# A change to a kernel

A Trainium2 kernel in raw Bass. Each change is traced through the code before it is run; then its result is given, and at the end why.

## The inputs

The reference program's inputs, by name, type and shape:

~~~text
L0_attn_x: float32 [4, 512, 128]
L0_attn_norm_w: float32 [128]
L0_attn_Wq: float32 [128, 128]
L0_attn_Wk: float32 [128, 128]
L0_attn_Wv: float32 [128, 128]
L0_attn_Wbeta: float32 [8, 128]
L0_attn_bbeta: float32 [8]
L0_attn_Wig: float32 [8, 128]
L0_attn_big: float32 [8]
L0_attn_Wog: float32 [8, 128]
L0_attn_bog: float32 [8]
L0_attn_Wout: float32 [128, 128]
L0_attn_bout: float32 [128]
L0_ffn_weight: float32 [128, 128]
L0_ffn_aux_weight1: float32 [128, 128]
L0_ffn_aux_weight2: float32 [128, 128]
L0_ffn_bias: float32 [128]
L1_attn_weight: float32 [2048, 128]
L1_ffn_router_w: float32 [128, 8]
L1_ffn_router_b: float32 [8]
L1_ffn_w1: float32 [8, 128, 512]
L1_ffn_b1: float32 [8, 512]
L1_ffn_w2: float32 [8, 512, 128]
L1_ffn_b2: float32 [8, 128]
L1_ffn_game_emb: float32 [8, 128]
L2_attn_w_qkv: float32 [128, 384]
L2_attn_wo: float32 [128, 128]
L2_attn_lambda_q1: float32 [8]
L2_attn_lambda_q2: float32 [8]
L2_attn_lambda_k1: float32 [8]
L2_attn_lambda_k2: float32 [8]
L2_attn_norm_w: float32 [16, 8]
L2_ffn_router_w: float32 [8, 128]
L2_ffn_w1: float32 [8, 128, 512]
L2_ffn_w2: float32 [8, 512, 128]
L3_attn_Wq: float32 [128, 128]
L3_attn_Wk: float32 [128, 128]
L3_attn_Wv: float32 [128, 128]
L3_attn_norm_w: float32 [8, 16]
L3_attn_Wo: float32 [128, 128]
L3_attn_bo: float32 [128]
L3_attn_diff_weight: float32 []
L3_ffn_gate_w: float32 [128, 8]
L3_ffn_w1: float32 [8, 128, 64]
L3_ffn_w2: float32 [8, 64, 128]
L3_ffn_w3: float32 [8, 128, 64]
~~~

## The kernel

This version passes the check below. Parts that the changes do not touch are left out, as marked.

~~~python
from contextlib import ExitStack
import numpy as np
import concourse.bass as bass
from concourse import mybir
F32 = mybir.dt.float32
I32 = mybir.dt.int32
U32 = mybir.dt.uint32
BF16 = mybir.dt.bfloat16
ALU = mybir.AluOpType
ACT = mybir.ActivationFunctionType
AX = mybir.AxisListType.X
P = 128
B, L, C = 4, 512, 128
NT = B * L // P
TB = L // P
LN_EPS = 1e-5
E = 8
HI = 512
IT = HI // P
# ... lines 20 to 28 left out
        self.sem = ctx.enter_context(nc.semaphore(name))
        self.start = 0
    def at(self, n):
        return n + self.start
# ... lines 33 to 35 left out
    def passed(self, n):
        self.start += n
class Chain:
    def __init__(self, eng, signal, base=0):
        self.eng, self.counted, self.base, self.n = eng, signal, base, 0
    def link(self, ins):
        self.n += 1
        ins.then_inc(self.counted.sem, 1)
# ... lines 44 to 96 left out
class Kernel:
    def __init__(self, nc, ctx, a, out):
# ... lines 99 to 102 left out
        sb = self.sb
        self.X = sb("X", [P, NT, C])
        self.N = sb("N", [P, NT, C])
        self.nT = sb("nT", [P, NT * P])
        self.ident = sb("ident", [P, P])
# ... lines 108 to 111 left out
        self.psum = ctx.enter_context(nc.psum_tensor("psum", [P, 8, 512], F32))
        self.banks = [self.psum[:, i, :] for i in range(8)]
# ... lines 114 to 127 left out
        self.f3d = sb("f3d", [P, IT, P])
        self.f3sel = sb("f3sel", [3 * E, IT * P])
        self.f3asked = self.f3kept = False
        self.CENTRE = sb("CENTRE", [P, P])
        self.ahead = {n: self.semaphore_of(f"ahead_{n}") for n in "turned columns".split()}
        self.ahead["scored"] = self.semaphore_of("route_scored")
        names = "fresh stats moments variance root shift rows rows_act turned ready".split()
        self.norm = {n: self.semaphore_of(f"norm_{n}") for n in names}
    def sb(self, name, shape, dt=F32, ctx=None):
        return (ctx or self.ctx).enter_context(self.nc.sbuf_tensor(name, shape, dt))
# ... lines 138 to 144 left out
    def semaphore_of(self, name):
        if name not in self.named:
            self.named[name] = Signal(self.nc, self.ctx, name)
        return self.named[name]
    def load(self):
# ... lines 150 to 153 left out
        with nc.Block() as block:
            @block.sync
            def _(sp):
                for b in range(B):
                    sp.dma_start(self.X[:, b * TB:(b + 1) * TB, :], a["x"][:, b * TB:(b + 1) * TB, :]
                                 ).then_inc(loaded[b].sem, 16)
                sp.dma_start(self.ident[:], a["ident"]).then_inc(consts.sem, 16)
# ... lines 161 to 181 left out
            def _(dve):
# ... lines 183 to 186 left out
                dve.tensor_copy(self.identb[:], self.ident[:])
                dve.tensor_scalar(self.CENTRE[:], self.ident[:], -1.0 / C, None, ALU.add).then_inc(centre.sem, 1)
# ... lines 189 to 197 left out
    def store_batch(self, sp, b):
        t = slice(b * TB, (b + 1) * TB)
        sp.dma_start(self.out[:, t, :], self.X[:, t, :]).then_inc(self.semaphore_of("stored").sem, 16)
    def store(self):
        stored = self.semaphore_of("stored")
        with self.nc.Block() as block:
            @block.sync
            def _(sp):
                sp.dma_start(self.out, self.X[:]).then_inc(stored.sem, 16)
                sp.wait_ge(stored.sem, 16)
    def moments(self, dve, b):
        S = self.norm
        for t in range(b * TB, (b + 1) * TB):
            last = dve.bn_stats(self.stats[:, t, :], self.X[:, t, :])
# ... lines 212 to 215 left out
        S = self.norm
# ... lines 217 to 221 left out
        S = self.norm
# ... lines 223 to 228 left out
    def parts_of(self, kind):
        if kind not in self.parts:
            self.parts[kind] = self.nc.dram_tensor(f"parts{kind}", (2, B, 8, P, L), BF16).ap()
# ... lines 232 to 244 left out
    def score_ahead(self, pe, done=None):
        if not self.routes:
            return
        S, banks = self.ahead, self.banks
# ... lines 249 to 254 left out
        for b in range(B):
# ... lines 256 to 259 left out
            for j in range(TB):
                last = pe.transpose(banks[b % 2][:, j * P:(j + 1) * P], self.X[:, b * TB + j, :], self.ident[:])
            last.then_inc(S["turned"].sem, 1)
# ... lines 263 to 265 left out
    def take_ahead(self, act, b):
        if not self.routes:
            return
        S = self.ahead
        act.wait_ge(S["turned"].sem, S["turned"].at(b + 1))
        act.activation(self.nT[:, b * L:(b + 1) * L], self.banks[b % 2], ACT.Copy).then_inc(S["columns"].sem, 1)
    def ahead_passed(self):
        if self.routes:
            self.ahead["turned"].passed(B)
            self.ahead["columns"].passed(B)
    def norm_scale(self, dve):
        S, rs = self.norm, self.rs
# ... lines 278 to 282 left out
    def norm_all_rows(self, act):
        S, rs = self.norm, self.rs
        self.norm_root(act)
        act.wait_ge(S["shift"].sem, S["shift"].at(1))
        for b in range(B):
            for t in range(b * TB, (b + 1) * TB):
                last = act.activation(self.N[:, t, :], self.X[:, t, :], ACT.Identity, bias=rs[:, 3, t:t + 1],
# ... lines 290 to 292 left out
        S = self.norm
# ... lines 294 to 296 left out
    def norm_rows(self, dve):
        S, rs = self.norm, self.rs
# ... lines 299 to 301 left out
        for b in range(B):
            for t in range(b * TB, (b + 1) * TB - (1 if b else 0)):
                ins = dve.tensor_scalar(self.N[:, t, :], self.X[:, t, :], self.mv[:, t, 0:1], rs[:, 2, t:t + 1],
                                        ALU.subtract, ALU.mult)
            ins.then_inc(S["rows"].sem, 1)
# ... lines 307 to 311 left out
    def norm_last_row(self, act, b):
        S, rs = self.norm, self.rs
        act.wait_ge(S["shift"].sem, S["shift"].at(1))
        t = (b + 1) * TB - 1
        act.activation(self.N[:, t, :], self.X[:, t, :], ACT.Identity, bias=rs[:, 3, t:t + 1], scale=rs[:, 2, t:t + 1]
                       ).then_inc(S["rows_act"].sem, 1)
    def norm_take(self, act, b):
        S = self.norm
        act.wait_ge(S["turned"].sem, S["turned"].at(b + 1))
# ... lines 321 to 327 left out
    def norm_turn(self, pe, b):
        S = self.norm
        self.norm_rows_done(pe, b)
        for j in range(TB):
            last = pe.transpose(self.banks[b][:, j * P:(j + 1) * P], self.N[:, b * TB + j, :], self.ident[:])
        last.then_inc(S["turned"].sem, 1)
    def norm_rows_done(self, eng, b):
        S = self.norm
# ... lines 336 to 340 left out
    def norm_passed(self):
        S = self.norm
        for n in ("variance", "root", "shift"):
            S[n].passed(1)
        for n in ("rows", "turned", "ready"):
            S[n].passed(B)
        S["rows_act"].passed(B - 1)
    def ffn0(self):
# ... lines 349 to 368 left out
        w, banks, X = self.f0w, self.banks, self.X
        fresh = self.norm["fresh"]
        with nc.Block() as block:
# ... lines 372 to 396 left out
            def _(dve):
# ... lines 398 to 408 left out
                for b in range(B):
                    dve.wait_ge(tanhed.sem, tanhed.at(b + 1))
                    s = slice(b * TB, (b + 1) * TB)
                    dve.scalar_tensor_tensor(out=X[:, s, :], in0=y[:, s, :], scalar=0.5, in1=X[:, s, :],
# ... lines 413 to 449 left out
    def gla(self):
        nc, a, X, nT, banks, psum = self.nc, self.a, self.X, self.nT, self.banks, self.psum
        stage = ExitStack()
        def sb(name, shape, dt=F32):
            return self.sb(f"g_{name}", shape, dt, stage)
# ... lines 455 to 478 left out
        HS = sb("HS", [P, 2, P])
# ... lines 480 to 500 left out
        S = {n: self.semaphore_of(f"gla_{n}") for n in names + loop_names}
        with nc.Block() as block:
# ... lines 503 to 521 left out
            def _(pe):
# ... lines 523 to 539 left out
                pe.matmul(banks[4][:, 0:P], LO[:], self.ident[:], start=False, stop=True).then_inc(S["sums"].sem, 1)
            @block.scalar
            def _(act):
# ... lines 543 to 547 left out
                act.activation(Z[:, 3], Z[:, 3], ACT.Ln, bias=1.0).then_inc(S["exps"].sem, 1)
# ... lines 549 to 556 left out
            def _(dve):
# ... lines 558 to 562 left out
                dve.tensor_tensor(X[:], X[:], BO[:].unsqueeze(1).broadcast_to([P, NT, C]), ALU.add)
# ... lines 564 to 609 left out
        def per_head(ap, it, w):
            return ap[:, bass.ds(it.tile, 1)].rearrange("p o h -> p (o h)").unsqueeze(2).broadcast_to([P, NH0, w])
        end = Item(TB - 1, B - 1)
        with nc.Block() as block:
# ... lines 614 to 620 left out
            def _(pool):
                def stage_tile(it):
                    need(pool, "proj", it, -1)
                    pool.tensor_copy(HS[:, it.p, :], nT[:, bass.ds(it.column, P)]).then_inc(S["tile"].sem, 1)
# ... lines 625 to 643 left out
            def _(pe):
                def project(it):
                    need(pe, "tile", it, 1)
                    need(pe, "vv", it, 0)
                    pe.matmul(banks[0][:, 0:W3], HS[:, it.p, :], WA[:, 0:W3], start=True, stop=True
# ... lines 649 to 657 left out
                def sums_of(it):
                    return CT[:, bass.ds(it.tile, 1), :].rearrange("r o t -> r (o t)")
                def turn(it):
                    need(pe, "rot", it, 1)
                    need(pe, "eft", it, 0)
                    for s in range(2):
                        pe.transpose(banks[3][:, s * P:(s + 1) * P], QK[:, it.b, s * P:(s + 1) * P], self.ident[:])
                    pe.matmul(banks[3][:, 2 * P:3 * P], SEL[:], sums_of(it), start=True, stop=True
                              ).then_inc(S["qkT"].sem, 1)
# ... lines 667 to 696 left out
                def step(c, b, first, last):
                    old, now, nxt, new = (Item(c, b, off, first, last) for off in (-1, 0, 1, 2))
                    sim(now)
                    if nxt.real:
                        turn(nxt)
# ... lines 702 to 712 left out
                turn(Item(0, 0))
# ... lines 714 to 718 left out
            def _(act):
                act.preload_act_table(ACT.Exp)
                def decay(it):
                    need(act, "expo", it, 1)
                    need(act, "attn", it, -3)
                    for h in range(NH0):
                        last = act.activation(D[:, it.b, h * P:(h + 1) * P], banks[1 + h // 4][:, h % 4 * P:(h % 4 + 1) * P],
                                              ACT.Exp, bias=NCUM[:, bass.ds(it.tile, 1), h].rearrange("p o -> p o"))
# ... lines 727 to 749 left out
            def _(dve):
                def early(it):
# ... lines 752 to 755 left out
                    angles = bass.ds(it.angles, 2 * C)
# ... lines 757 to 778 left out
                def state(it):
                    need(dve, "masked", it, 1)
                    dve.scalar_tensor_tensor(out=M[:, it.b, :], in0=M[:, it.b, :], scalar=MD[:, bass.ds(it.tile, 1)],
                                             in1=UM[:], op0=ALU.mult, op1=ALU.add).then_inc(S["state"].sem, 1)
                def residual(it):
                    need(dve, "outp", it, 1)
                    xt = X[:, bass.ds(it.tile, 1)].rearrange("p o c -> p (o c)")
                    dve.tensor_tensor(xt, banks[6][:, C:2 * C], xt, ALU.add).then_inc(S["x"].sem, 1)
# ... lines 787 to 814 left out
        written.passed(16)
        landed.passed(48)
    def moe(self, kind):
        nc, a, X, N, nT, rt, banks = self.nc, self.a, self.X, self.N, self.nT, self.rt, self.banks
# ... lines 819 to 825 stand in the diff
        fixed = sb("fixed", [P, FIXED[kind]])
        UPTO = sb("UPTO", [P, P])
        UPTOB = sb("UPTOB", [P, P], BF16)
# ... lines 829 to 842 left out
        PSUM = sb("PSUM", [P, M])
        PI = sb("PI", [P, 3, M], I32)
        PF = sb("PF", [P, 2, M])
        EQ = sb("EQ", [P, M, R], BF16)
        RHS = sb("RHS", [P, M, 2, R], BF16)
        OHS = sb("OHS", [P, M, P], BF16)
        LOW = sb("LOW", [P, R])
        SLOT = sb("SLOT", [P, 3, R])
        ROWS = sb("ROWS", [P, 2, R], I32)
        AFTER = sb("AFTER", [P, 2, R, E])
        EID = sb("EID", [P, R])
        EIDI = sb("EIDI", [P, R], I32)
# ... lines 855 to 863 stand in the diff
        YB = [N[:]] + ([] if one else [sb("YB", [P, NT, C])[:]])
        aux = [(fixed[:], f"fixed{kind}"), (UPTO[:], "upto")]
        if one:
            b1 = sb("b1", [P, E, IT])
            b2 = sb("b2", [P, NT * P])
            game = sb("game", [P, E])
            TB1 = sb("TB1", [P, R, IT, E])
            B1 = sb("B1", [P, R, IT])
            TG = sb("TG", [P, R, E])
            GAME = sb("GAME", [P, 2, R])
            OHT = sb("OHT", [P, P])
            aux += [(b1[:], "b1"), (b2[:], "b2"), (game[:], "game")]
        small = self.semaphore_of("stage_load")
        rows_dram = self.dram("rows", ((1 + NT) * P, C))
        y_dram = self.dram(f"y{kind}", ((1 + M + R) * P, C))
# ... lines 879 to 882 left out
        names = ("chosen ranked placed spread inverted indexed experts tabled turned xt up gelu "
                 "down y chosen_t bias added mixed weighed constants").split()
        S = {n: self.semaphore_of(f"moe_{n}") for n in names}
# ... lines 886 to 893 stand in the diff
        at = 0
        const = {}
        for name, n in (("over", 16), ("tri", E * E), ("cols", P), ("tile", M), ("row", 1), ("spare", R), ("slots", R)):
            const[name] = fixed[:, at:at + n]
# ... lines 898 to 903 stand in the diff
                load(sp)
                for b in range(B):
                    sp.wait_ge(self.norm["rows"].sem, self.norm["rows"].at(b + 1))
# ... lines 907 to 910 left out
                for e in range(E):
                    sp.dma_start(DOWN[:, e, :], w[e, :, HI:2 * HI]).then_inc(resident.sem, 16)
# ... lines 913 to 915 left out
                for r in range(R):
                    e = sp.value_load(EIDI[0:1, r:r + 1], min_val=0, max_val=E - 1)
                    if r >= DEEP:
# ... lines 919 to 926 stand in the diff
                        sp.dma_start(YB[k][:, b * TB:(b + 1) * TB, :],
                                     y_dram[m * P:(m + TB) * P].rearrange("(t p) c -> p t c", p=P)
                                     ).then_inc(back[b].sem, 16)
            @block.gpsimd
            def _(pool):
                pool.memset(ONESB[:], 1.0)
                pool.memset(RESET[:, :, 1:M], 1.0)
                pool.memset(RESET[:, :, 0:1], 0.0).then_inc(S["constants"].sem, 1)
                pool.wait_ge(small.sem, small.at(16 * len(aux)))
                pool.tensor_scalar(UPTOB[:], UPTO[:], 1.0, None, ALU.subtract).then_inc(S["constants"].sem, 1)
# ... lines 937 to 949 stand in the diff
                pool.wait_ge(S["indexed"].sem, S["indexed"].at(1))
                for r in range(AHEAD):
                    gather(r)
                for r in range(R):
                    scatter(r)
                    if r + AHEAD < R:
                        gather(r + AHEAD)
# ... lines 957 to 974 stand in the diff
                def down(r, e):
                    if r == 0:
                        pe.wait_ge(resident.sem, resident.at(16 * E))
                    pe.wait_ge(S["gelu"].sem, S["gelu"].at(r + 1))
# ... lines 979 to 993 stand in the diff
                        pe.matmul(banks[bank], self.identb[:], OHS[:, 0:4, :].rearrange("p m t -> p (m t)"),
                                  start=True, stop=True)
                pe.wait_ge(S["constants"].sem, S["constants"].at(2))
# ... lines 997 to 1001 left out
                if one:
# ... lines 1003 to 1005 left out
                for m in range(M):
                    pe.wait_ge(S["spread"].sem, S["spread"].at(m + 1))
                    last = pe.matmul(banks[2][:, 0:2 * R], OHS[:, m, :], RHS[:, m].rearrange("p a r -> p (a r)"),
                                     start=(m == 0), stop=(m == M - 1))
                last.then_inc(S["inverted"].sem, 1)
                pe.wait_ge(S["experts"].sem, S["experts"].at(1))
                of = expert(0)
# ... lines 1013 to 1032 stand in the diff
                self.score_ahead(pe, fresh)
            @block.scalar
            def _(act):
                best = rt[:, 2]
                self.norm_all_rows(act)
                if not one:
# ... lines 1039 to 1041 left out
                    act.activation(best[:, :, 1], best[:, :, 0], ACT.Exp).then_inc(S["powered"].sem, 1)
                else:
                    act.wait_ge(S["chosen_t"].sem, S["chosen_t"].at(1))
                    act.activation(OHT[:], banks[7][:, 0:P], ACT.Copy).then_inc(S["chosen_t"].sem, 1)
# ... lines 1046 to 1061 stand in the diff
                    for b in range(B):
                        act.wait_ge(back[b].sem, back[b].at(32))
                        if b == 0:
                            act.wait_ge(S["weighed"].sem, S["weighed"].at(1))
# ... lines 1066 to 1075 left out
            def _(dve):
# ... lines 1077 to 1093 left out
                if one:
# ... lines 1095 to 1105 left out
                if not one:
# ... lines 1107 to 1129 left out
                ch.link(dve.tensor_tensor(EQ[:], PF[:, 0].unsqueeze(2).broadcast_to([P, M, R]),
                                          const["slots"].unsqueeze(1).broadcast_to([P, M, R]), ALU.is_equal))
                dve.tensor_tensor(RHS[:, :, 0, :], EQ[:], const["tile"].unsqueeze(2).broadcast_to([P, M, R]), ALU.mult)
# ... lines 1133 to 1138 left out
                ch.link(dve.tensor_copy(LOW[:], banks[2][:, R:2 * R]))
                ch.link(dve.scalar_tensor_tensor(out=d, in0=banks[2][:, 0:R], scalar=float(P), in1=LOW[:], op0=ALU.mult,
# ... lines 1141 to 1149 left out
                if not one:
# ... lines 1151 to 1160 left out
                if one:
# ... lines 1162 to 1166 left out
                    ch.link(dve.tensor_tensor(TB1[:], is_of.unsqueeze(2).broadcast_to([P, R, IT, E]),
                                              b1[:].rearrange("p e n -> p n e").unsqueeze(1).broadcast_to([P, R, IT, E]),
                                              ALU.mult))
                    ch.link(dve.tensor_reduce(GAME[:, 0], TG[:], AX, ALU.add))
                    ch.link(dve.tensor_scalar(GAME[:, 1], GAME[:, 0], 0.1, None, ALU.mult))
# ... lines 1172 to 1205 stand in the diff
                    t = slice(b * TB, (b + 1) * TB)
                    dve.wait_ge(back[b].sem, back[b].at(16 * K))
                    if not one:
                        ch.link(dve.tensor_tensor(YB[0][:, t, :], YB[0][:, t, :],
                                                  CW[:, 0, t].unsqueeze(2).broadcast_to([P, TB, C]), ALU.mult))
                    ins = dve.tensor_tensor(X[:, t, :], YB[0][:, t, :], X[:, t, :], ALU.add)
                    if not one:
                        ch.link(ins)
                        dve.wait_ge(S["mixed"].sem, S["mixed"].at(b + 1))
                        ins = dve.tensor_tensor(X[:, t, :], YB[1][:, t, :], X[:, t, :], ALU.add)
                    ins.then_inc(fresh.sem, 1)
# ... lines 1217 to 1229 left out
        for n in ("turned", "xt", "up", "gelu", "down", "y"):
            S[n].passed(R)
        stored.passed(16 * (B + 1))
        small.passed(16 * len(aux))
        self.norm_rows_passed()
        self.moments_passed()
        self.ahead_passed()
        fresh.passed(B)
# ... lines 1238 to 1247 stand in the diff
            back[b].passed(16 * K)
        if one:
            S["tabled"].passed(1)
            S["chosen_t"].passed(2)
            S["bias"].passed(B)
            S["added"].passed(B)
# ... lines 1254 to 1259 left out
    def ffn3(self):
        nc, X, nT, cw, rt, rs, banks = self.nc, self.X, self.nT, self.cw, self.rt, self.rs, self.banks
# ... lines 1262 to 1270 left out
        SELB = self.scratch("f3selb", [3 * E, IT * P], BF16, stage)
# ... lines 1272 to 1274 left out
        hT = self.scratch("f3hT", [P, 2, IT, L], F32, stage)
        if not kept:
            FIX = self.scratch("f3fix", [P, 2, L], BF16, stage)
        S = {n: self.semaphore_of(f"f3_{n}") for n in "cols ct parts expand z tanh h".split()}
# ... lines 1279 to 1282 left out
        U = B * IT
        BANK_OF = (0, 1, 3, 2)
        counts = {}
        with nc.Block() as block:
# ... lines 1287 to 1304 left out
            def _(pe):
                def project(u):
                    b, it = divmod(u, IT)
# ... lines 1308 to 1319 left out
                def expand(u):
                    b, it = divmod(u, IT)
                    if u < 2:
                        pe.wait_ge(S["ct"].sem, S["ct"].at(u + 1))
                    elif it == 0:
# ... lines 1325 to 1329 left out
                def down(b, t):
                    out = banks[2 + (b + 1) % 2]
                    if t == 0:
                        pe.wait_ge(S["h"].sem, S["h"].at(IT * (b + 1)))
# ... lines 1334 to 1337 left out
                    for it in range(IT):
                        last = pe.matmul(out[:, t * P:(t + 1) * P], hT[:, b % 2, it, t * P:(t + 1) * P],
                                         self.f3d[:, it, :], start=(it == 0), stop=(it == IT - 1))
# ... lines 1341 to 1355 left out
                for u in range(U):
# ... lines 1357 to 1359 left out
                    if u >= IT:
                        down(u // IT - 1, u % IT)
                for t in range(TB):
                    down(B - 1, t)
# ... lines 1364 to 1398 left out
            def _(dve):
# ... lines 1400 to 1448 left out
                def hidden(u):
                    b, it = divmod(u, IT)
# ... lines 1451 to 1455 left out
                def residual(b):
                    dve.wait_ge(S["out"].sem, S["out"].at(TB * (b + 1)))
                    x = X[:, b * TB:(b + 1) * TB, :].rearrange("p t c -> p (t c)")
# ... lines 1459 to 1465 left out
                for u in range(U):
# ... lines 1467 to 1469 left out
                    if u >= 2 * IT and u % IT == 0:
                        residual(u // IT - 2)
                    if u >= 2 * IT and u % IT == 2:
                        seen(u // IT - 2)
# ... lines 1474 to 1498 left out
    def diff_attention(self, kind):
        nc, a, X, N, nT, psum, banks = self.nc, self.a, self.X, self.N, self.nT, self.psum, self.banks
# ... lines 1501 to 1506 left out
        DV = 2 * dims
        W = DV + 1
# ... lines 1509 to 1511 left out
        GW = 4 * GROUP * W
        copies = (((0, (0, 1, 2)), (1, (3, 5)), (2, (4,))), ((0, (2, 3, 4)), (1, (1, 5)), (2, (0,))))
        stage = ExitStack()
        def sb(name, shape, dt=F32):
            return self.sb(f"{name}_{kind}", shape, dt, stage)
# ... lines 1517 to 1521 left out
        MIX = sb("MIX", [P, 4])
# ... lines 1523 to 1532 left out
        V = sb("V", [P, NT, C])
        VST = sb("VST", [P, 2, TB, 2, 32])
        OT = sb("OT", [P, L])
        OS = sb("OS", [P, 2, TB, 4 * per_b, W])
        INV = sb("INV", [P, TB, 4 * per_b])
        TMP = sb("TMP", [P, TB, 4 * per_b, DV])
        RM = sb("RM", [P, 3, NT * 16])
        ON = N
        own = TMP[:].rearrange("p t x d -> p (t x d)")[:, 0:TB * C]
        G = {2: 16, 3: 1}[kind]
# ... lines 1543 to 1554 left out
        names = ("qk_proj qk_high qk_rest qk_mid qk_low vproj vready lam_dot peak reduced high_neg negated placed "
                 "shifted score exp vstage value taken gathered kept post mixed weighed tuned").split()
        S = {n: self.semaphore_of(f"at_{n}") for n in names}
# ... lines 1558 to 1588 left out
        for n in range(items):
            for i in range(16):
                ring.append(("score", n, i))
                if i in AT_PLACE and n + 1 < items:
                    ring.append(("place", n + 1, AT_PLACE.index(i)))
                if i == AT_GATHER and ended(n - 2) is not None:
                    ring.append(("gather", ended(n - 2), 0))
                if i in AT_PROJECT and split_at(n) is not None:
                    ring.append(("project", split_at(n), AT_PROJECT.index(i)))
        ring += [("gather", ended(n), 0) for n in (items - 2, items - 1) if ended(n) is not None]
        turn = {u: r for r, u in enumerate(ring)}
        def bank_of(u):
            return banks[5 + turn[u] % 3]
# ... lines 1602 to 1613 left out
        with nc.Block() as block:
            @block.sync
            def _(sp):
                done = ("qk_high", "qk_mid", "qk_low")
                load(sp)
                for b in range(B):
# ... lines 1620 to 1630 left out
                    for h in range(2):
# ... lines 1632 to 1637 left out
                        for j in range(slots):
                            to = slice(j * width, (j + 1) * width)
                            for s, dst in ((0, QS[to, b % buffers, half, :]), (1, KM[to, b % buffers, half, j % half_slots, :])):
                                src = scratch[s, b].rearrange("c (d k g) t -> k (c d) g t", k=slots, g=8)[j, :, half, :]
                                if b or s == 0:
                                    sp.dma_start(dst, src).then_inc(stacked[b % 2 * 2 + h].sem, 16)
# ... lines 1644 to 1646 left out
            def _(pe):
                def bank_free(u):
                    r = turn[u]
# ... lines 1650 to 1654 left out
                    elif user[0] == "place":
                        pe.wait_ge(S["shifted"].sem, S["shifted"].at(stacks * user[1] + user[2] + 1))
                    elif user[0] == "gather":
# ... lines 1658 to 1710 left out
                def gather(u):
# ... lines 1712 to 1717 left out
                    last.then_inc(S["gathered"].sem, 1)
# ... lines 1719 to 1743 left out
                for n in range(items):
                    for i in range(16):
# ... lines 1746 to 1748 left out
                        if i in AT_PLACE and n + 1 < items:
                            place(n + 1, AT_PLACE.index(i))
                        if i == AT_GATHER and ended(n - 2) is not None:
                            gather(ended(n - 2))
                        if i in AT_PROJECT and split_at(n) is not None:
                            u = ("project", split_at(n), AT_PROJECT.index(i))
                            bank_free(u)
                            project(u[1], u[2], bank_of(u))
                        if i in AT_VALUE and n:
                            value(n - 1, AT_VALUE.index(i))
# ... lines 1759 to 1764 left out
            def _(act):
                def high(b, s, src):
# ... lines 1767 to 1769 left out
                    act.activation(PART[:, s, 0, :], src, ACT.Copy).then_inc(S["qk_high"].sem, 1)
# ... lines 1771 to 1786 left out
                def take(u):
                    act.wait_ge(S["value"].sem, S["value"].at(GROUP * (u + 1)))
                    if u:
                        act.wait_ge(S["gathered"].sem, S["gathered"].at(u))
# ... lines 1791 to 1813 left out
                for h in range(2):
                    if h == 1:
                        act.wait_ge(stacked[0].sem, stacked[0].at(16 * 2 * slots))
                    for j in range(slots):
                        to, half = slice(j * width, (j + 1) * width), slice(4 * h, 4 * h + 4)
                        src = scratch[1, 0].rearrange("c (d k g) t -> k (c d) g t", k=slots, g=8)[j, :, half, :]
                        act.dma_start(KM[to, 0, half, j % half_slots, :], src).then_inc(stacked[h].sem, 16)
                for s in range(stacks):
                    shift(0, s)
                for n in range(items):
                    for i in range(16):
                        exp(n, i)
                        if i in AT_PLACE and n + 1 < items:
                            shift(n + 1, AT_PLACE.index(i))
                        if i == AT_TAKE and ended(n - 2) is not None:
                            take(ended(n - 2))
                        if split_at(n) is not None:
                            b = split_at(n)
                            if i in AT_PROJECT:
                                s = AT_PROJECT.index(i)
                                high(b, s, bank_of(("project", b, s)))
                            if i - 2 in AT_PROJECT:
                                mid(b, AT_PROJECT.index(i - 2))
# ... lines 1837 to 1841 left out
            def _(dve):
                mixed = Chain(dve, S["mixed"])
                def rest(b, s, src):
# ... lines 1845 to 1847 left out
                    dve.tensor_tensor(REST[:, s, :], src, PART[:, s, 0, :], ALU.subtract
# ... lines 1849 to 1857 left out
                def keep(u):
                    b, g = divmod(u, per_bg)
                    dve.wait_ge(S["gathered"].sem, S["gathered"].at(u + 1))
                    dve.tensor_copy(OS[:, b % 2, :, 4 * GROUP * g:4 * GROUP * (g + 1), :],
                                    bank_of(("gather", u, 0))[:, 0:TB * GW].rearrange("p (t j w) -> p t j w", t=TB, w=W)
                                    ).then_inc(S["kept"].sem, 1)
                def post(b, k):
# ... lines 1865 to 1873 left out
                    if k == 0:
                        ins = dve.reciprocal(inv, flat[:, :, DV])
                    elif k == 1:
                        ins = dve.tensor_scalar(odd, odd, MIX[:, 0:1], None, ALU.mult)
                    elif k == 2:
                        ins = dve.tensor_tensor(tmp, flat[:, :, 0:DV],
                                                inv.unsqueeze(2).broadcast_to([P, TB * 4 * per_b, DV]), ALU.mult)
                    elif k == 3:
                        ins = dve.tensor_tensor(ON[:, b * TB:(b + 1) * TB, :].rearrange("p t (h d) -> p (t h) d", d=DV),
                                                both[:, :, 0, :], both[:, :, 1, :], ALU.add)
                    elif k == 4:
                        on = ON[:, b * TB:(b + 1) * TB, :].rearrange("p t c -> p (t c)")
                        ins = dve.tensor_tensor(own, on, on, ALU.mult)
                    else:
                        ins = dve.tensor_reduce(RM[:, 0, b * TB * G:(b + 1) * TB * G],
                                                own.rearrange("p (x w) -> p x w", w=C // G), AX, ALU.add)
                    ins.then_inc(S["post"].sem, 1)
# ... lines 1891 to 1912 left out
                for n in range(items):
                    for i in range(8):
# ... lines 1915 to 1924 left out
                        if split_at(n) is not None and 2 * i - 1 in AT_PROJECT:
                            b, s = split_at(n), AT_PROJECT.index(2 * i - 1)
# ... lines 1927 to 1933 left out
            def _(pool):
# ... lines 1935 to 1947 left out
                def values(n):
# ... lines 1949 to 1953 left out
                    src = V[:, b * TB:(b + 1) * TB, g * 2 * DV:(g + 1) * 2 * DV]
                    at = 16 * (n % GROUP)
                    pool.tensor_copy(VST[:, n % 2, :, :, at:at + DV], src.rearrange("p t (h d) -> p t h d", h=2)
# ... lines 1957 to 1962 left out
                def bias(b):
                    s = slice(b * TB, (b + 1) * TB)
                    pool.wait_ge(S["weighed"].sem, S["weighed"].at(1))
                    pool.tensor_tensor(X[:, s, :], X[:, s, :], BO[:].unsqueeze(1).broadcast_to([P, TB, C]), ALU.add
                                       ).then_inc(S["tuned"].sem, 1)
# ... lines 1968 to 1971 left out
                for n in range(items):
# ... lines 1973 to 1985 left out
                    if kind == 3 and 1 <= n <= B:
                        bias(n - 1)
# ... lines 1988 to 2003 left out
        for n in ("taken", "gathered", "kept"):
# ... lines 2005 to 2024 left out
    def attention1(self):
        nc, a, X, N, nT, psum, banks = self.nc, self.a, self.X, self.N, self.nT, self.psum, self.banks
# ... lines 2027 to 2031 left out
        def sb(name, shape, dt=F32):
            return self.sb(f"{name}_1", shape, dt, stage)
# ... lines 2034 to 2043 left out
        scratch = nc.dram_tensor("parts1", (2, B, 6, P, L), BF16).ap()
        names = "qk_proj qk_high qk_rest qk_mid qk_low score exp value taken gathered joined inverted".split()
        S = {n: self.semaphore_of(f"at_{n}") for n in names}
# ... lines 2047 to 2060 left out
        turn = {u: r for r, u in enumerate(ring)}
# ... lines 2062 to 2071 left out
        with nc.Block() as block:
# ... lines 2073 to 2100 left out
            def _(pe):
# ... lines 2102 to 2131 left out
                def gather(n, j):
# ... lines 2133 to 2140 left out
                    last.then_inc(S["gathered"].sem, 1)
# ... lines 2142 to 2169 left out
            def _(act):
                def high(b, src):
# ... lines 2172 to 2175 left out
                    act.activation(PART[:, 0, :], src, ACT.Copy).then_inc(S["qk_high"].sem, 1)
# ... lines 2177 to 2217 left out
            def _(dve):
                def rest(b, src):
# ... lines 2220 to 2222 left out
                    dve.tensor_tensor(REST[:], src, PART[:, 0, :], ALU.subtract).then_inc(S["qk_rest"].sem, 1)
# ... lines 2224 to 2228 left out
                def take(n, j):
                    dve.wait_ge(S["value"].sem, at2("value", n, j))
                    if n:
                        dve.wait_ge(S["gathered"].sem, at2("gathered", n - 1, j))
                    dve.tensor_copy(OT[:, j, :], banks[4 + j]).then_inc(S["taken"].sem, 1)
                def join(n, j):
                    dve.wait_ge(S["gathered"].sem, at2("gathered", n, j))
# ... lines 2236 to 2292 left out
    def attention_out(self, kind, ON, WO, MIX, EX, RM, G):
        nc, X, banks = self.nc, self.X, self.banks
        fresh = self.norm["fresh"]
        step, sqrt_in, sqrt_out, ready, proj, turned, taken = (
            self.semaphore_of(f"out_{n}") for n in "step sqrt_in sqrt_out ready proj turned taken".split())
        ONT = EX[:].rearrange("p a t j l -> p (a t j l)")[:, 0:NT * C]
        W = C // G
        RM = RM[:, :, 0:NT * G]
        eps = 1e-6 if kind == 2 else float(np.finfo(np.float32).eps)
        with nc.Block() as block:
            @block.vector
            def _(dve):
                ch = Chain(dve, step)
                dve.tensor_scalar(RM[:, 1, :], RM[:, 0, :], 1.0 / W, eps, ALU.mult, ALU.add).then_inc(sqrt_in.sem, 1)
                dve.wait_ge(sqrt_out.sem, sqrt_out.at(1))
                ch.link(dve.reciprocal(RM[:, 1, :], RM[:, 2, :]))
                if kind == 2:
                    for b in range(B):
                        for t in range(TB):
                            rms = RM[:, 1, (b * TB + t) * G:(b * TB + t + 1) * G]
                            ins = dve.tensor_tensor(
# ... lines 2314 to 2316 left out
                        ins.then_inc(ready.sem, 1)
                else:
                    ch.link(dve.tensor_scalar(RM[:, 1, :], RM[:, 1, :], MIX[:, 1:2], None, ALU.mult))
                for b in range(B):
                    dve.wait_ge(proj.sem, proj.at(b + 1))
                    s = slice(b * TB, (b + 1) * TB)
                    if kind == 3:
                        for t in range(b * TB, (b + 1) * TB):
                            ins = dve.scalar_tensor_tensor(out=X[:, t, :], in0=banks[4 + b][:, (t - b * TB) * C:(t - b * TB + 1) * C],
                                                           scalar=RM[:, 1, t:t + 1], in1=X[:, t, :], op0=ALU.mult, op1=ALU.add)
                    else:
                        y = banks[4 + b].rearrange("p (t c) -> p t c", t=TB)
                        ins = dve.tensor_tensor(X[:, s, :], y, X[:, s, :], ALU.add)
                    ins.then_inc(fresh.sem, 1)
# ... lines 2331 to 2337 left out
            def _(act):
                act.wait_ge(sqrt_in.sem, sqrt_in.at(1))
                act.activation(RM[:, 2, :], RM[:, 1, :], ACT.Sqrt).then_inc(sqrt_out.sem, 1)
                if kind == 3:
                    for b in range(B):
                        act.wait_ge(turned.sem, turned.at(b + 1))
# ... lines 2344 to 2347 left out
            def _(pe):
                if kind == 3:
                    for b in range(B):
                        for j in range(TB):
                            last = pe.transpose(banks[b][:, j * P:(j + 1) * P], ON[:, b * TB + j, :], self.ident[:])
                        last.then_inc(turned.sem, 1)
                for b in range(B):
                    src = taken if kind == 3 else ready
                    pe.wait_ge(src.sem, src.at(b + 1))
# ... lines 2357 to 2379 left out
def layout(i):
# ... lines 2381 to 2389 left out
    b2 = np.zeros((E, NT, NT, P), np.float32)
# ... lines 2391 to 2394 left out
    for n in (1, 2):
        down = i[f"L{n}_ffn_w2"].reshape(E, IT, P, C).transpose(0, 2, 1, 3).reshape(E, P, IT * C)
# ... lines 2397 to 2429 left out
~~~

## The check

Each version is built for the chip and then run in the instruction-level simulator with its race detector on. The run must end, and the outputs must be finite and agree with the reference within bounds. A version can fail by a data race, a semaphore race, a deadlock, NaN or inf, wrong values, a read of memory that it has not written, or a refusal by the build. The simulator fills memory that was never written with NaN and refuses most reads of bytes that still belong to an earlier tile.

## Change 1, to the kernel above

~~~diff
--- before.py
+++ after.py
@@ -819,7 +819,10 @@
         one, K = kind == 1, kind
         M = K * NT
         R = SLOT_TILES[kind]
-        AHEAD, DEEP = 8, 5
+        AHEAD, DEEP = 12, 5
+        TURNS, UPS = 5, 2 if one else 3
+        XS, HS, YS = 6, UPS + 1, 12
+        IN_FLIGHT, OUT_FLIGHT = 6, 4
         stage = ExitStack()
         def sb(name, shape, dt=F32):
             return self.scratch(f"m_{name}", shape, dt, stage)
@@ -855,9 +858,9 @@
         W = sb("W", [P, DEEP, HI])
         DOWN = sb("DOWN", [P, E, HI])
         XG = sb("XG", [P, AHEAD, P])
-        XT = sb("XT", [P, 2, P])
-        H = sb("H", [P, 2, IT * P])
-        Y = sb("Y", [P, 3, P])
+        XT = sb("XT", [P, XS, P])
+        H = sb("H", [P, HS, IT * P])
+        Y = sb("Y", [P, YS, P])
         fix_now = not one and 2 not in self.parts
         if fix_now:
             FIX = sb("FIX", [P, 2, L], BF16)
@@ -886,8 +889,8 @@
         S |= {n: self.semaphore_of(f"route_{n}") for n in ("step", "shifted", "powered")}
         stored = self.semaphore_of("moe_stored")
         resident = self.semaphore_of("moe_resident")
-        gathered = [self.semaphore_of(f"moe_gathered{i}") for i in range(AHEAD)]
-        scattered = [self.semaphore_of(f"moe_scattered{i}") for i in range(3)]
+        gathered = [self.semaphore_of(f"moe_gathered{i}") for i in range(IN_FLIGHT)]
+        scattered = [self.semaphore_of(f"moe_scattered{i}") for i in range(OUT_FLIGHT)]
         weights = [self.semaphore_of(f"moe_weights{i}") for i in range(DEEP)]
         back = [self.semaphore_of(f"moe_back{b}") for b in range(B)]
         w = a[f"w_{kind}"]
@@ -898,6 +901,11 @@
             at += n
         s3, sr = [P, NT, E], [P, R, E]
         counts = {}
+        up_banks = [banks[i] for i in (2, 3, 4, 7)[:UPS + 1]]
+        def turn_at(r):
+            return banks[r % 2][:, 0:P]
+        def down_at(r):
+            return banks[5 + r % 2][:, 0:P]
         with nc.Block() as block:
             @block.sync
             def _(sp):
@@ -919,8 +927,8 @@
                         sp.wait_ge(S["up"].sem, S["up"].at(r - DEEP + 1))
                     sp.dma_start(W[:, r % DEEP, :], w[bass.ds(e, 1), :, 0:HI].rearrange("e p n -> p (e n)")
                                  ).then_inc(weights[r % DEEP].sem, 16)
-                for i in range(3):
-                    sp.wait_ge(scattered[i].sem, scattered[i].at(16 * len(range(i, R, 3))))
+                for i in range(OUT_FLIGHT):
+                    sp.wait_ge(scattered[i].sem, scattered[i].at(16 * len(range(i, R, OUT_FLIGHT))))
                 for b in range(B):
                     for k in range(K):
                         m = 1 + k * NT + b * TB
@@ -937,13 +945,17 @@
                 def gather(r):
                     if r >= AHEAD:
                         pool.wait_ge(S["turned"].sem, S["turned"].at(r - AHEAD + 1))
+                    if r >= IN_FLIGHT:
+                        pool.wait_ge(gathered[r % IN_FLIGHT].sem, gathered[r % IN_FLIGHT].at(16 * (r // IN_FLIGHT)))
                     pool.indirect_dma_start(XG[:, r % AHEAD, :], None, rows_dram,
                                             bass.IndirectOffsetOnAxis(ap=ROWS[:, 0, r:r + 1].bitcast(U32), axis=0)
-                                            ).then_inc(gathered[r % AHEAD].sem, 16)
+                                            ).then_inc(gathered[r % IN_FLIGHT].sem, 16)
                 def scatter(r):
                     pool.wait_ge(S["y"].sem, S["y"].at(r + 1))
+                    if r >= OUT_FLIGHT:
+                        pool.wait_ge(scattered[r % OUT_FLIGHT].sem, scattered[r % OUT_FLIGHT].at(16 * (r // OUT_FLIGHT)))
                     pool.indirect_dma_start(y_dram, bass.IndirectOffsetOnAxis(ap=ROWS[:, 1, r:r + 1].bitcast(U32), axis=0),
-                                            Y[:, r % 3, :], None).then_inc(scattered[r % 3].sem, 16)
+                                            Y[:, r % YS, :], None).then_inc(scattered[r % OUT_FLIGHT].sem, 16)
                 if fix_now:
                     self.fill_fixed(pool, FIX)
                 pool.wait_ge(stored.sem, stored.at(16 * (B + 1)))
@@ -957,18 +969,18 @@
             @block.tensor
             def _(pe):
                 def turn(r):
-                    pe.wait_ge(gathered[r % AHEAD].sem, gathered[r % AHEAD].at(16 * (r // AHEAD + 1)))
+                    pe.wait_ge(gathered[r % IN_FLIGHT].sem, gathered[r % IN_FLIGHT].at(16 * (r // IN_FLIGHT + 1)))
                     if r >= 2:
                         pe.wait_ge(S["xt"].sem, S["xt"].at(r - 1))
-                    pe.transpose(banks[r % 2][:, 0:P], XG[:, r % AHEAD, :], self.ident[:]).then_inc(S["turned"].sem, 1)
+                    pe.transpose(turn_at(r), XG[:, r % AHEAD, :], self.ident[:]).then_inc(S["turned"].sem, 1)
                 def up(r):
                     pe.wait_ge(S["xt"].sem, S["xt"].at(r + 1))
                     pe.wait_ge(weights[r % DEEP].sem, weights[r % DEEP].at(16 * (r // DEEP + 1)))
-                    if r >= 2:
-                        pe.wait_ge(S["gelu"].sem, S["gelu"].at(r - 1))
+                    if r > UPS:
+                        pe.wait_ge(S["gelu"].sem, S["gelu"].at(r - UPS))
                     for it in range(IT):
-                        last = pe.matmul(banks[2 + r % 2][:, it * P:(it + 1) * P], W[:, r % DEEP, it * P:(it + 1) * P],
-                                         XT[:, r % 2, :], start=True, stop=True)
+                        last = pe.matmul(up_banks[r % len(up_banks)][:, it * P:(it + 1) * P], W[:, r % DEEP, it * P:(it + 1) * P],
+                                         XT[:, r % XS, :], start=True, stop=True)
                     last.then_inc(S["up"].sem, 1)
                 def expert(r):
                     return pe.value_load(EIDI[0:1, r:r + 1], min_val=0, max_val=E - 1)
@@ -979,15 +991,15 @@
                     if r >= 2:
                         pe.wait_ge(S["y"].sem, S["y"].at(r - 1))
                     for it in range(IT):
-                        last = pe.matmul(banks[4 + r % 2][:, 0:P], H[:, r % 2, it * P:(it + 1) * P], DOWN[:, bass.ds(e, 1), it * P:(it + 1) * P].rearrange("p e n -> p (e n)"),
+                        last = pe.matmul(down_at(r), H[:, r % HS, it * P:(it + 1) * P], DOWN[:, bass.ds(e, 1), it * P:(it + 1) * P].rearrange("p e n -> p (e n)"),
                                          start=(it == 0), stop=(it == IT - 1))
                     last.then_inc(S["down"].sem, 1)
                 def bias(b):
                     if b == 0:
                         pe.wait_ge(S["chosen_t"].sem, S["chosen_t"].at(2))
-                    if b >= 2:
-                        pe.wait_ge(S["added"].sem, S["added"].at(b - 1))
-                    pe.matmul(banks[6 + b % 2], OHT[:], b2[:, b * L:(b + 1) * L], start=True, stop=True
+                    if b:
+                        pe.wait_ge(S["added"].sem, S["added"].at(b))
+                    pe.matmul(banks[7], OHT[:], b2[:, b * L:(b + 1) * L], start=True, stop=True
                               ).then_inc(S["bias"].sem, 1)
                 def unread(bank, n):
                     for _ in range(n):
@@ -1013,20 +1025,26 @@
                 turn(0)
                 turn(1)
                 up(0)
+                turn(2)
+                turn(3)
+                up(1)
+                turn(4)
+                for r in range(2, UPS):
+                    up(r)
                 for r in range(R):
-                    if r + 2 < R:
-                        turn(r + 2)
-                    if r + 1 < R:
-                        up(r + 1)
+                    if r + TURNS < R:
+                        turn(r + TURNS)
+                    if r + UPS < R:
+                        up(r + UPS)
                     down(r, of)
                     if r + 1 < R:
                         of = expert(r + 1)
-                    if one and r in (2, 3, 6, 7):
-                        bias((2, 3, 6, 7).index(r))
+                    if one and r in (2, 4, 6, 8):
+                        bias((2, 4, 6, 8).index(r))
                 if self.routes:
                     unread(3, 12)
-                    for i in range(3):
-                        pe.wait_ge(scattered[i].sem, scattered[i].at(16 * len(range(i, R, 3))))
+                    for i in range(OUT_FLIGHT):
+                        pe.wait_ge(scattered[i].sem, scattered[i].at(16 * len(range(i, R, OUT_FLIGHT))))
                     unread(3, 10)
                     pe.wait_ge(back[0].sem, back[0].at(16 * K))
                     unread(3, 6)
@@ -1046,16 +1064,16 @@
                 act.preload_act_table(ACT.Gelu)
                 for r in range(R):
                     act.wait_ge(S["up"].sem, S["up"].at(r + 1))
-                    if r >= 2:
-                        act.wait_ge(S["down"].sem, S["down"].at(r - 1))
+                    if r >= HS:
+                        act.wait_ge(S["down"].sem, S["down"].at(r - HS + 1))
                     if one:
                         if r == 0:
                             act.wait_ge(S["tabled"].sem, S["tabled"].at(1))
                         for it in range(IT):
                             s = slice(it * P, (it + 1) * P)
-                            last = act.activation(H[:, r % 2, s], banks[2 + r % 2][:, s], ACT.Gelu, bias=B1[:, r, it:it + 1])
+                            last = act.activation(H[:, r % HS, s], up_banks[r % len(up_banks)][:, s], ACT.Gelu, bias=B1[:, r, it:it + 1])
                     else:
-                        last = act.activation(H[:, r % 2, :], banks[2 + r % 2], ACT.Gelu)
+                        last = act.activation(H[:, r % HS, :], up_banks[r % len(up_banks)], ACT.Gelu)
                     last.then_inc(S["gelu"].sem, 1)
                 act.preload_act_table(ACT.Sqrt)
                 if not one:
@@ -1172,34 +1190,36 @@
                     dve.tensor_reduce(B1[:], TB1[:], AX, ALU.add).then_inc(S["tabled"].sem, 1)
                 def xt(r):
                     dve.wait_ge(S["turned"].sem, S["turned"].at(r + 1))
-                    if r >= 2:
-                        dve.wait_ge(S["up"].sem, S["up"].at(r - 1))
-                    src = banks[r % 2][:, 0:P]
+                    if r >= XS:
+                        dve.wait_ge(S["up"].sem, S["up"].at(r - XS + 1))
+                    src = turn_at(r)
                     if one:
-                        ins = dve.tensor_scalar(XT[:, r % 2, :], src, GAME[:, 1, r:r + 1], None, ALU.add)
+                        ins = dve.tensor_scalar(XT[:, r % XS, :], src, GAME[:, 1, r:r + 1], None, ALU.add)
                     else:
-                        ins = dve.tensor_copy(XT[:, r % 2, :], src)
+                        ins = dve.tensor_copy(XT[:, r % XS, :], src)
                     ins.then_inc(S["xt"].sem, 1)
                 def y(r):
                     dve.wait_ge(S["down"].sem, S["down"].at(r + 1))
-                    if r >= 3:
-                        dve.wait_ge(scattered[r % 3].sem, scattered[r % 3].at(16 * (r // 3)))
-                    dve.tensor_scalar(Y[:, r % 3, :], banks[4 + r % 2][:, 0:P], 0.5 if one else 1.0, None, ALU.mult
+                    if r >= YS:
+                        before = r - YS
+                        dve.wait_ge(scattered[before % OUT_FLIGHT].sem,
+                                    scattered[before % OUT_FLIGHT].at(16 * (before // OUT_FLIGHT + 1)))
+                    dve.tensor_scalar(Y[:, r % YS, :], down_at(r), 0.5 if one else 1.0, None, ALU.mult
                                       ).then_inc(S["y"].sem, 1)
                 def add_bias(b):
                     t = slice(b * TB, (b + 1) * TB)
                     dve.wait_ge(S["bias"].sem, S["bias"].at(b + 1))
-                    dve.scalar_tensor_tensor(out=X[:, t, :], in0=banks[6 + b % 2].rearrange("p (t c) -> p t c", t=TB),
+                    dve.scalar_tensor_tensor(out=X[:, t, :], in0=banks[7].rearrange("p (t c) -> p t c", t=TB),
                                              scalar=0.5, in1=X[:, t, :], op0=ALU.mult, op1=ALU.add
                                              ).then_inc(S["added"].sem, 1)
-                xt(0)
-                xt(1)
+                for r in range(TURNS):
+                    xt(r)
                 for r in range(R):
-                    if r + 2 < R:
-                        xt(r + 2)
+                    if r + TURNS < R:
+                        xt(r + TURNS)
                     y(r)
-                    if one and r in (3, 4, 7, 8):
-                        add_bias((3, 4, 7, 8).index(r))
+                    if one and r in (3, 5, 7, 9):
+                        add_bias((3, 5, 7, 9).index(r))
                 if one:
                     dve.wait_ge(S["added"].sem, S["added"].at(B))
                 for b in range(B):
@@ -1238,10 +1258,10 @@
         if fix_now:
             self.fixed_set.passed(1)
         resident.passed(16 * E)
-        for i in range(AHEAD):
-            gathered[i].passed(16 * len(range(i, R, AHEAD)))
-        for i in range(3):
-            scattered[i].passed(16 * len(range(i, R, 3)))
+        for i in range(IN_FLIGHT):
+            gathered[i].passed(16 * len(range(i, R, IN_FLIGHT)))
+        for i in range(OUT_FLIGHT):
+            scattered[i].passed(16 * len(range(i, R, OUT_FLIGHT)))
         for i in range(DEEP):
             weights[i].passed(16 * len(range(i, R, DEEP)))
         for b in range(B):
~~~

### Trace

1. Hunks in order.
   - Constants: AHEAD 8→12, TURNS 5, UPS 2 (`one`) or 3, XS 6, HS 3 or 4, YS 12, IN_FLIGHT 6, OUT_FLIGHT 4.
   - Buffers: XT 2→6 slots, H 2→3 or 4, Y 3→12, XG 8→12 through AHEAD.
   - Semaphores: `gathered` 8→6, `scattered` 3→4.
   - Helpers: `up_banks`, `turn_at` (banks 0, 1), `down_at` (banks 5, 6).
   - SP tail: waits on four scatter semaphores.
   - Pool: new waits in `gather` and `scatter`, new slot indices.
   - PE: `turn`, `up`, `down` and `bias` get new banks, slots and waits; new prologue, lookahead and bias trips.
   - ACT: H slot, bank and `down` wait.
   - DVE: XT and Y slots, waits, prologue and `add_bias` trips.
   - Bookkeeping: `passed` over the new lists.

2. Banks. For `one`, `(2, 3, 4, 7)[:UPS + 1]` gives 2, 3, 4; otherwise 2, 3, 4, 7. Turns hold 0 and 1, downs 5 and 6, bias 7. Bias runs only for `one`, where 7 is not an up bank, so the four uses are disjoint.

3. Gather completions. Gather 6 waits for `gathered[0]` at 16, so gather 0 has landed before a second increment of that semaphore is issued. Gather 13 uses semaphore 1 and waits for 16*2, meaning gathers 1 and 7. `turn(13)` then waits for 16*3. Could completions of two transfers mix below the threshold? The Trainium skill's DMA page warns of exactly that for two DMAs in flight sharing one semaphore; the added `if r >= IN_FLIGHT` wait closes it.

4. XG reuse. Gather 12 writes slot 0 and waits for `turned` at 1, which is `turn(0)`. Gather 17 writes slot 5 after `turned` 6, which is `turn(5)`. The read has ended because the increment sits on the transpose itself.

5. Scatter completions. Scatter 4 waits for `scattered[0]` at 16; scatter 9 waits for `scattered[1]` at 32, covering 1 and 5. Each semaphore has one transfer in flight. `y(12)` sets `before = 0` and waits for `scattered[0]` at 16 before writing slot 0. `y(17)` has before = 5 and waits for `scattered[1]` at 32. The count is exact even when scatter 9 has already raised that semaphore to 48. The tails of SP and PE use `len(range(i, R, OUT_FLIGHT))`, the full number on each.

6. Does the extra overlap of scatters clash in `y_dram`? Three could already be in flight; four may be now. The target rows come from `ROWS[:, 1, ...]`, whose construction is partly left out. No changed line makes the rows repeat.

7. Turn banks. `turn(2)` writes bank 0 after `xt` 1, so `xt(0)` has read it. `turn(4)` needs `xt` 3, so `xt(2)`. `turn(r + 5)` needs `xt` count r+4, so `xt(r + 3)`, two places earlier in the same bank. The old wait still matches the two banks despite TURNS = 5.

8. XT reuse. `xt(6)` writes slot 0 and waits for `up` 1. `xt(13)` writes slot 1 and waits for `up` 8, which covers `up(7)`, the previous reader of slot 1. `up(r)` reads slot r%6 after `xt` r+1.

9. Up banks. For `one`: `up(3)` reuses bank 2 and waits for `gelu` 1, so gelu(0) has read it; `up(10)` uses index 1 and waits for `gelu` 8, covering gelu(7). For kind 2: `up(4)` reuses bank 2 after `gelu` 1; `up(3)` first touches bank 7 and has no gelu wait. Does an older reader of bank 7 remain there? The printed reader `act.activation(OHT[:], banks[7][:, 0:P], ACT.Copy)` is in the `one` branch; `up(3)` also follows `xt` 4, which DVE reaches after its routing work. Some routing lines are left out, so other early banks cannot be listed.

10. H reuse. For `one`, gelu(3) writes slot 0 after `down` 1; for kind 2, gelu(4) writes slot 0 after `down` 1. `down(r)` waits for `gelu` r+1 and reads r%HS. Down banks 5 and 6: `down(2)` waits for `y` 1, so `y(0)` has read bank 5. Correct for two banks.

11. Is there a cycle in the prologue? PE issues turns 0 and 1, up 0, turns 2 and 3, up 1, turn 4, and for kind 2 also up 2. DVE issues `xt(0)` to `xt(4)`, none waiting on `up`. `turn(4)` needs only `xt(2)`; up(2) needs `xt(2)`. All inputs exist, since Pool issues twelve gathers first; gathers 6–11 wait only on earlier transfers.

12. Loop at r = 0: PE issues turn 5, up 2 or 3, down 0. DVE issues `xt(5)` then `y(0)`, and both producers are in this PE trip. At middle r = 7: `turn(12)` needs `xt(10)`, done in DVE trip 5, and gather 12, issued after scatter 0. `up(10)` for kind 2 needs `xt(10)`, `gelu` 7 and weights 10; SP loads weights 10 after `up` 6. `gelu(6)` needs at most down(3). `down(7)` needs `y(5)`. DVE `xt(12)` needs `up` 7. Every edge points to an earlier trip or an earlier instruction in this trip.

13. Pool at trip r issues scatter r, then gather r+12, which needs `turned` r+1; `turn(r)` precedes `down(r)` on PE, so it never waits on that scatter. Y(12) needs scatter 0 only. The last trips drop turn and up through the `< R` guards; turns 0–4 plus r+5 and ups 0–(UPS−1) plus r+UPS cover each index once.

14. Bias. bias(0) after down(2) waits for `chosen_t` 2, so the OHT copy out of bank 7 is over. bias(1) after down(4) waits for `added` 1. DVE adds it after `y(3)`, which needs only down(3) and turn 8 from PE trip 3. bias(2) after down(6) needs add_bias(1) after `y(5)`; bias(3) after down(8) needs add_bias(2) after `y(7)`. Add 3 follows `y(9)`. One bank with a wait on all previous adds has no overlap and no cycle. R's value is left out; the old trips reach 8 and M alone is 16.

15. Tail. `unread(3, 12)` writes bank 3, an up bank. Could ACT still read it? `down(R-1)` waited for `gelu` R, so no. The `score_ahead` transposes into banks 0 and 1 come after PE has passed the scatter and `back[0]` waits, past every `xt`.

16. Bookkeeping and space. `passed` adds 16*len over 6 and 4 lists, matching the issues, so the second call starts at true values. Growth per partition: XG 2048, XT 2048, Y 4608, H 2048 or 4096 bytes, at most 12800. The full total cannot be formed because other buffers and `scratch` are left out. Each new operand keeps its engine and memory kind.

17. Weighing. No printed line gives a race, cycle or wrong slot. The riskiest new access is `y(r)` refilling Y while scatters share four semaphores; the `before` wait together with the OUT_FLIGHT wait closes it. Remaining doubt lies in the unseen space total and early bank use. A pass is expected.

Verdict before the run: it passes the check (chance of passing: 85 in 100).

### Result

The version passed the check. It also gave the right result on a Trainium2 chip.

## Why change 1 passed

A near version failed with a data race:

~~~text
PsumBankConflict: PSUM bank conflict (core 0): PE WRITE(psum) and the earlier DVE READ(psum) both use PSUM bank 1, partitions 0-31, and nothing orders them: the earlier instruction is DVE instruction #435 and engine PE is only synchronized with DVE instructions through #434.
[cut]
~~~

From that version to this one (the hunks that bear on the fault; 4 others are left out):

~~~diff
--- before.py
+++ after.py
@@ -821,6 +821,6 @@
         R = SLOT_TILES[kind]
         AHEAD, DEEP = 12, 5
-        TURNS, UPS = 5, 3
-        TS, XS, HS, DS, YS = 8, 6, 4, 4, 12
+        TURNS, UPS = 5, 2 if one else 3
+        XS, HS, YS = 6, UPS + 1, 12
         IN_FLIGHT, OUT_FLIGHT = 6, 4
         stage = ExitStack()
@@ -902,10 +902,9 @@
         s3, sr = [P, NT, E], [P, R, E]
         counts = {}
-        up_banks = [banks[i] for i in (2, 3, 4, 6)]
+        up_banks = [banks[i] for i in (2, 3, 4, 7)[:UPS + 1]]
         def turn_at(r):
-            s = r % TS
-            return banks[s % 2][:, (s // 2) * P:(s // 2 + 1) * P]
+            return banks[r % 2][:, 0:P]
         def down_at(r):
-            return banks[5][:, (r % DS) * P:(r % DS + 1) * P]
+            return banks[5 + r % 2][:, 0:P]
         with nc.Block() as block:
             @block.sync
@@ -972,14 +971,14 @@
                 def turn(r):
                     pe.wait_ge(gathered[r % IN_FLIGHT].sem, gathered[r % IN_FLIGHT].at(16 * (r // IN_FLIGHT + 1)))
-                    if r >= TS:
-                        pe.wait_ge(S["xt"].sem, S["xt"].at(r - TS + 1))
+                    if r >= 2:
+                        pe.wait_ge(S["xt"].sem, S["xt"].at(r - 1))
                     pe.transpose(turn_at(r), XG[:, r % AHEAD, :], self.ident[:]).then_inc(S["turned"].sem, 1)
                 def up(r):
                     pe.wait_ge(S["xt"].sem, S["xt"].at(r + 1))
                     pe.wait_ge(weights[r % DEEP].sem, weights[r % DEEP].at(16 * (r // DEEP + 1)))
-                    if r >= 4:
-                        pe.wait_ge(S["gelu"].sem, S["gelu"].at(r - 3))
+                    if r > UPS:
+                        pe.wait_ge(S["gelu"].sem, S["gelu"].at(r - UPS))
                     for it in range(IT):
-                        last = pe.matmul(up_banks[r % 4][:, it * P:(it + 1) * P], W[:, r % DEEP, it * P:(it + 1) * P],
+                        last = pe.matmul(up_banks[r % len(up_banks)][:, it * P:(it + 1) * P], W[:, r % DEEP, it * P:(it + 1) * P],
                                          XT[:, r % XS, :], start=True, stop=True)
                     last.then_inc(S["up"].sem, 1)
~~~

The easiest place to break is PE issuing turns five trips ahead of `down` while turns share banks 0 and 1. `turn(r)` writes `turn_at(r)`, that is `banks[r % 2][:, 0:P]`. The line that keeps it right is `pe.wait_ge(S["xt"].sem, S["xt"].at(r - 1))` for `r >= 2`: count r-1 means `xt(r - 2)`, the last reader of that bank, has finished. `turn(3)` waits for count 2, so for `xt(1)`.

The near version used eight column slots over the same two banks (`TS` 8) and waited only from `r >= TS`, at `r - TS + 1`. That protects columns, not banks. Turns 1 and 3 both fell in bank 1, and turn 3 had no `xt` wait of its own. If its prologue, which is not printed, has the order of this version's, PE's only earlier `xt` wait was in `up(0)`, at count 1.

The message fits: PE writes bank 1, and PE is ordered with DVE only through #434. Likely #434 is `xt(0)`, #435 is `xt(1)` and the writer is `turn(3)`; the pair is not named.

The deciding rule is the message's: two engines on one PSUM bank and partitions need an order. The Trainium skill's PSUM page agrees: disjoint columns of one bank and quadrant still collide, raising an error with wrong data. The near version on a chip: not run.

The trace in hindsight. The forecast was right. Step 7 decided it: `turn(4)` needs `xt` 3 and `turn(r + 5)` needs `xt(r + 3)`, the previous reader of the same bank. Step 17 instead named the Y refill as the riskiest access; the near run points to the turn banks.

Step 14 is false in "needs only down(3) and turn 8 from PE trip 3". `add_bias(0)` also waits for `bias` 1, and `xt(8)` before it waits for `up` 3, that is `up(2)`. Both are issued by PE earlier, so no cycle follows.

Steps 6, 9, 14 and 16 met left-out lines: scatter rows, early bank users, R, the space total. The pass settles them for the runs made.

To carry over. When a lookahead over PSUM banks is deepened, check that each write waits for the last read by another engine anywhere in that bank and those partitions, not merely in the same columns.
